# A change to a kernel

A Trainium2 kernel in Tile for eight cores. Each change is traced through the code before it is run; then its result is given, and at the end why.

## The inputs

From the reference program:

~~~python
kernel_name = 'mk_adj_resnorm_d4_adj_r2_09accc'
~~~

The reference program's inputs, by name, type and shape, before any split over the cores:

~~~text
x: bfloat16 [16, 512, 128]
adj: bfloat16 [512, 512]
L0_gnn_node_vec1: bfloat16 [512, 10]
L0_gnn_node_vec2: bfloat16 [10, 512]
L0_gnn_W: bfloat16 [896, 128]
L0_gnn_b: bfloat16 [128]
L1_gnn_W1: bfloat16 [256, 128]
L1_gnn_b1: bfloat16 [256]
L1_gnn_g1: bfloat16 [256]
L1_gnn_be1: bfloat16 [256]
L1_gnn_W2: bfloat16 [128, 256]
L1_gnn_b2: bfloat16 [128]
L1_gnn_g2: bfloat16 [128]
L1_gnn_be2: bfloat16 [128]
L2_gnn_Wg0: bfloat16 [128, 128]
L2_gnn_bg0: bfloat16 [128]
L2_gnn_Wg1: bfloat16 [128, 128]
L2_gnn_bg1: bfloat16 [128]
L2_gnn_Wih: bfloat16 [4, 512, 128]
L2_gnn_Whh: bfloat16 [4, 512, 128]
L2_gnn_bih: bfloat16 [4, 512]
L2_gnn_bhh: bfloat16 [4, 512]
L3_gnn_alpha_train: bfloat16 [512]
L3_gnn_w: bfloat16 [128, 128]
L3_gnn_d: bfloat16 [128]
L3_gnn_fc_in_w: bfloat16 [128, 128]
L3_gnn_fc_in_b: bfloat16 [128]
~~~

## The kernel

This version passes the check below.

~~~python
import math
from contextlib import ExitStack
from concourse import mybir
BF = mybir.dt.bfloat16
F32 = mybir.dt.float32
I32 = mybir.dt.int32
ALU = mybir.AluOpType
ACTF = mybir.ActivationFunctionType
AX = mybir.AxisListType
def input_shard_spec():
    return {"x": (("core_a", "core_b", "hbm"), None, None)}
def kernel(tc, ins, outs):
    nc = tc.nc
    out = outs[0]
    GROUPS = [list(range(8))]
    DT = 1.0 / 8.0
    EPS = 1e-5
    S128 = math.sqrt(128.0)
    V, A, P, TE = nc.vector, nc.scalar, nc.gpsimd, nc.tensor
    mm = nc.tensor.matmul
    GATE = [0, 1, 2, 3]
    with ExitStack() as es:
        sb = es.enter_context(tc.sbuf_pool(name="sb", bufs=1))
        wk = es.enter_context(tc.sbuf_pool(name="wk", bufs=2))
        pp = es.enter_context(tc.psum_pool(name="pp", bufs=1))
        es.enter_context(tc.manual_schedule())
        cnt = [0]
        def T(shape, dt, name):
            return sb.tile(shape, dt, name=name)
        def PS(bank, shape=(128, 512), dt=F32):
            cnt[0] += 1
            return pp.tile(list(shape), dt, name="ps%d" % cnt[0], offset=2048 * bank)
        A_sb = T([128, 4, 512], BF, "A_sb")
        xr = T([128, 2, 4, 128], BF, "xr")
        nv1 = T([128, 4, 10], BF, "nv1")
        nv2 = T([10, 512], BF, "nv2")
        W0 = T([128, 7, 128], BF, "W0")
        W1n = T([128, 2, 128], BF, "W1n")
        W2n = T([128, 256], BF, "W2n")
        Wg0 = T([128, 128], BF, "Wg0")
        Wg1 = T([128, 128], BF, "Wg1")
        Wihn = T([128, 4, 4, 128], BF, "Wihn")
        Whhn = T([128, 3, 4, 128], BF, "Whhn")
        w3 = T([128, 128], BF, "w3")
        fc = T([128, 128], BF, "fc")
        alp = T([128, 4], BF, "alp")
        b8 = T([128, 4, 128], BF, "b8")
        cols = T([128, 12], BF, "cols")
        adjv = ins["adj"].rearrange("(p t) m -> p t m", t=4)
        nc.sync.dma_start(out=nv1[:], in_=ins["L0_gnn_node_vec1"].rearrange("(p t) k -> p t k", t=4))
        nc.scalar.dma_start(out=nv2[:], in_=ins["L0_gnn_node_vec2"][:, :])
        nc.scalar.dma_start(out=alp[:], in_=ins["L3_gnn_alpha_train"].rearrange("(p t) -> p t", t=4))
        nc.sync.dma_start(out=A_sb[:, 0:2, :], in_=adjv[:, 0:2, :])
        nc.scalar.dma_start(out=A_sb[:, 2:4, :], in_=adjv[:, 2:4, :])
        nc.sync.dma_start(out=xr[:], in_=ins["x"].rearrange("b (p t) d -> p b t d", t=4))
        nc.scalar.dma_start(out=W0[:], in_=ins["L0_gnn_W"].rearrange("(k d) o -> d k o", d=128))
        A.preload_act_table_set("natural_log_exp_and_others")
        idn = T([128, 128], BF, "idn")
        ones = T([128, 128], BF, "ones")
        nones = T([128, 1], BF, "nones")
        E4 = T([128, 4, 512], BF, "E4")
        onesw = T([128, 512], BF, "onesw")
        V.memset(idn[:], 0.0)
        V.memset(onesw[:], 1.0)
        V.memset(ones[:], 1.0)
        V.memset(E4[:], 0.0)
        V.memset(nones[:], -1.0)
        V.memset(b8[:], 0.0)
        P.affine_select(out=idn[:], in_=idn[:], compare_op=ALU.not_equal, fill=1.0, base=0,
                        pattern=[[-1, 128]], channel_multiplier=1)
        Cm = T([128, 128], BF, "Cm")
        P.tensor_scalar(Cm[:], idn[:], -1.0 / 128.0, None, ALU.add)
        P.affine_select(out=E4[:], in_=E4[:], compare_op=ALU.not_equal, fill=1.0, base=0,
                        pattern=[[1, 4], [-1, 512]], channel_multiplier=4)
        def col(name, j, n=1):
            nc.sync.dma_start(out=cols[:, j:j + n], in_=ins[name][:].rearrange("(c p) -> p c", p=128))
        col("L0_gnn_b", 0)
        nc.sync.dma_start(out=W1n[:], in_=ins["L1_gnn_W1"].rearrange("(c p) d -> p c d", p=128))
        nc.sync.dma_start(out=W2n[:], in_=ins["L1_gnn_W2"][:, :])
        nc.sync.dma_start(out=w3[:], in_=ins["L3_gnn_w"][:, :])
        col("L3_gnn_d", 9)
        nc.sync.dma_start(out=fc[:], in_=ins["L3_gnn_fc_in_w"][:, :])
        col("L1_gnn_g1", 1, 2)
        col("L1_gnn_be1", 3, 2)
        nc.sync.dma_start(out=Wihn[:], in_=ins["L2_gnn_Wih"].rearrange("q (g m) h -> m q g h", g=4))
        col("L3_gnn_fc_in_b", 10)
        col("L1_gnn_g2", 5)
        col("L1_gnn_be2", 6)
        nc.sync.dma_start(out=Wg0[:], in_=ins["L2_gnn_Wg0"][:, :])
        nc.sync.dma_start(out=Wg1[:], in_=ins["L2_gnn_Wg1"][:, :])
        col("L2_gnn_bg0", 7)
        col("L2_gnn_bg1", 8)
        nc.sync.dma_start(out=b8[0:4], in_=ins["L2_gnn_bih"].rearrange("q (g m) -> g q m", g=4))
        nc.sync.dma_start(out=b8[4:8], in_=ins["L2_gnn_bhh"].rearrange("q (g m) -> g q m", g=4))
        nc.sync.dma_start(out=Whhn[:], in_=ins["L2_gnn_Whh"][1:4].rearrange("q (g m) h -> m q g h", g=4))
        b0c, g1c, be1c, g2c, be2c = cols[:, 0:1], cols[:, 1:3], cols[:, 3:5], cols[:, 5:6], cols[:, 6:7]
        bg0c, bg1c, d3c, fcbc = cols[:, 7:8], cols[:, 8:9], cols[:, 9:10], cols[:, 10:11]
        def bc(ap, n=128):
            return ap.to_broadcast([128, n])
        def rep4(ap, k=4):
            return ap.unsqueeze(1).to_broadcast([ap.shape[0], k, 128])
        def rb(ap):
            return ap.unsqueeze(2).to_broadcast([128, ap.shape[1], 128])
        WihT = T([128, 4, 4, 128], BF, "WihT")
        WhhT = T([128, 3, 4, 128], BF, "WhhT")
        idf = T([128, 128], F32, "idf")
        wTf = T([128, 2, 128], F32, "wTf")
        dcl = T([128, 1], F32, "dcl")
        idc = T([128, 128], F32, "idc")
        M1 = T([128, 128], F32, "M1")
        M2 = T([128, 128], F32, "M2")
        M4 = T([128, 128], F32, "M4")
        Q = T([128, 9, 128], F32, "Q")
        ImM = T([128, 128], F32, "ImM")
        S = T([128, 8, 128], F32, "S")
        Fb = T([128, 9, 128], F32, "Fb")
        G = T([128, 9, 128], BF, "G")
        bin9 = T([128, 9], F32, "bin9")
        Gp = T([128, 9, 128], BF, "Gp")
        Pn = T([128, 4, 512], BF, "Pn")
        P2T = T([128, 4, 512], BF, "P2T")
        P3T = T([128, 4, 512], BF, "P3T")
        alf = T([128, 4], F32, "alf")
        ind = T([128, 4, 256], BF, "ind")
        icol = T([128, 4], BF, "icol")
        Dg0 = T([128, 128], BF, "Dg0")
        ale = T([128, 4], F32, "ale")
        m1c = T([128, 4], F32, "m1c")
        alcb = T([128, 4], BF, "alcb")
        PT = T([128, 4, 512], BF, "PT")
        tmpP = T([128, 4, 512], BF, "tmpP")
        SH = 0.125
        CB = [float(math.comb(8, a)) for a in range(9)]
        def f_tr(W, D, q, bank, eng):
            p = PS(bank, (128, 4, 128), BF)
            for s in range(4):
                TE.transpose(p[:, s, :], W[:, q, GATE[s], :], idn[:])
            return lambda e=eng: e(out=D[:, q], in_=p[:])
        def f_c0():
            P.memset(m1c[:], -1.0)
            P.tensor_copy(out=idf[:], in_=idn[:])
            P.tensor_scalar(idc[:], idf[:], 1.0 - DT, None, ALU.mult)
            P.tensor_scalar(Q[:, 0, :], idf[:], -1.0 / 128.0, None, ALU.add)
            P.tensor_scalar(S[:, 7, :], Q[:, 0, :], DT, None, ALU.mult)
            for a in range(9):
                P.memset(bin9[:, a:a + 1], CB[a] / (128.0 * SH))
        def f_m2():
            p = PS(2, (128, 128))
            mm(p[:], lhsT=wTf[:, 1, :], rhs=wTf[:, 0, :], start=True, stop=True)
            V.scalar_tensor_tensor(out=M1[:], in0=p[:], scalar=DT, in1=idc[:], op0=ALU.mult, op1=ALU.add)
        def f_a():
            p = PS(3, (128, 2, 128))
            mm(p[:, 0, :], lhsT=M1[:], rhs=Q[:, 0, :], start=True, stop=True, skip_group_check=True)
            mm(p[:, 1, :], lhsT=M1[:], rhs=M1[:], start=True, stop=True, skip_group_check=True)
            A.copy(out=Q[:, 1, :], in_=p[:, 0, :])
            A.copy(out=M2[:], in_=p[:, 1, :])
        def f_b():
            p = PS(0, (128, 3, 128))
            mm(p[:, 0:2, :], lhsT=M2[:], rhs=Q[:, 0:2, :], start=True, stop=True, skip_group_check=True)
            mm(p[:, 2, :], lhsT=M2[:], rhs=M2[:], start=True, stop=True, skip_group_check=True)
            A.copy(out=Q[:, 2:4, :], in_=p[:, 0:2, :])
            A.copy(out=M4[:], in_=p[:, 2, :])
        def f_c():
            p = PS(0, (128, 4, 128))
            mm(p[:], lhsT=M4[:], rhs=Q[:, 0:4, :], start=True, stop=True)
            return lambda: A.copy(out=Q[:, 4:8, :], in_=p[:])
        def f_d(bank):
            p = PS(bank, (128, 128))
            mm(p[:], lhsT=M4[:], rhs=Q[:, 4, :], start=True, stop=True)
            return lambda: V.tensor_copy(out=Q[:, 8, :], in_=p[:])
        def f_S(a, bank):
            p = PS(bank, (128, 128))
            mm(p[:], lhsT=ImM[:], rhs=S[:, a, :], start=True, stop=True)
            def ev():
                V.scalar_tensor_tensor(out=S[:, a - 1, :], in0=Q[:, 8 - a, :], scalar=DT * CB[a], in1=p[:],
                                       op0=ALU.mult, op1=ALU.add)
                if a == 1:
                    P.tensor_add(out=S[:, 0, :], in0=S[:, 0, :], in1=Q[:, 0, :])
            return ev
        def f_F(i, bank):
            p = PS(bank, (128, 3, 128))
            mm(p[:], lhsT=fc[:], rhs=Qb[:, 3 * i:3 * i + 3, :], start=True, stop=True)
            return lambda eng: eng(out=Fb[:, 3 * i:3 * i + 3, :], in_=p[:])
        def f_G(a):
            if a == 8:
                P.tensor_copy(out=G[:, 8, :], in_=Fb[:, 0, :])
            else:
                P.tensor_scalar(Fb[:, 8 - a, :], Fb[:, 8 - a, :], CB[a], None, ALU.mult)
                P.tensor_add(out=G[:, a, :], in0=Fb[:, 8 - a, :], in1=S[:, a, :])
        betc = T([128, 9], BF, "betc")
        Qb = T([128, 9, 128], BF, "Qb")
        def f_B0(bank):
            p = PS(bank, (128, 9))
            for k in range(9):
                mm(p[:, k:k + 1], lhsT=Qb[:, k, :], rhs=fcbc, start=True, stop=True, skip_group_check=True)
            return lambda: V.tensor_mul(out=betc[:], in0=p[:], in1=bin9[:])
        def f_Gp(i, bank):
            p = PS(bank, (128, 3, 128))
            mm(p[:], lhsT=Cm[:], rhs=G[:, 3 * i:3 * i + 3, :], start=True, stop=False, skip_group_check=True)
            for j in range(3):
                k = 8 - 3 * i - j
                mm(p[:, j, :], lhsT=bc(betc[:, k:k + 1]), rhs=idn[:], start=False, stop=(j == 2),
                   skip_group_check=True)
            return lambda eng: eng(out=Gp[:, 3 * i:3 * i + 3, :], in_=p[:])
        def f_P(dst, src, u, bank, ks=(0, 1, 2, 3), p=None):
            if p is None:
                p = PS(bank)
            for t in ks:
                mm(p[:], lhsT=Pn[:, t, u::4], rhs=src[:, t, :], start=(t == 0), stop=(t == 3))
            if ks[-1] < 3:
                return p
            return lambda eng: eng(out=dst[:, u, :], in_=p[:])
        def f_al():
            P.tensor_scalar(ale[:], ale[:], 1.0, None, ALU.add)
            P.tensor_tensor(out=alf[:], in0=ale[:], in1=m1c[:], op=ALU.pow)
            P.tensor_scalar(alf[:], alf[:], 0.5 * DT, None, ALU.mult)
            P.tensor_copy(out=alcb[:], in_=alf[:])
        def f_ind():
            P.tensor_add(out=icol[:], in0=idn[:, 0:4], in1=idn[:, 4:8])
            for s in range(4):
                P.tensor_copy(out=ind[:, s, :], in_=bc(icol[:, GATE[s]:GATE[s] + 1], 256))
            P.tensor_mul(out=Dg0[:], in0=idn[:], in1=bc(bg0c))
        def f_PT0(u):
            (P if u < 2 else V).tensor_sub(out=tmpP[:, u, :], in0=AT[:, u, :], in1=E4[:, u, :])
        def f_PT(u):
            P.tensor_mul(out=PT[:, u, :], in0=tmpP[:, u, :], in1=al_bc[:])
        def warm(bank, n, w=512):
            p = PS(bank)
            for _ in range(n):
                mm(p[:, 0:w], lhsT=onesw[:, 0:128], rhs=onesw[:, 0:w], start=True, stop=True)
        A.activation(ale[:], alp[:], ACTF.Exp, scale=-1.0)
        f_c0()
        warm(7, 5, 384)
        nv1T = T([10, 4, 128], BF, "nv1T")
        p = PS(0, (128, 4, 128), BF)
        for t in range(4):
            TE.transpose(p[0:10, t, :], nv1[:, t, :], idn[:])
        V.tensor_copy(out=nv1T[:], in_=p[0:10])
        warm(7, 3, 256)
        mx = T([128, 4], F32, "mx")
        nmx = T([128, 4], F32, "nmx")
        ssum = T([128, 4], F32, "ssum")
        zs = []
        for t in range(4):
            p = PS(1 + t)
            mm(p[:], lhsT=nv1T[:, t, :], rhs=nv2[:], start=True, stop=True)
            z = T([128, 512], F32, "z%d" % t)
            V.tensor_scalar(z[:], p[:], 0.0, 0.0, ALU.max, ALU.max, accum_out=mx[:, t:t + 1])
            V.tensor_scalar(nmx[:, t:t + 1], mx[:, t:t + 1], -1.0, None, ALU.mult)
            zs.append(z)
        def expo(t):
            e = wk.tile([128, 512], BF, name="e")
            A.activation(e[:], zs[t][:], ACTF.Exp, bias=nmx[:, t:t + 1], accum_out=ssum[:, t:t + 1])
        AT = T([128, 4, 512], BF, "AT")
        pA = [PS(b, (128, 4, 128), BF) for b in (5, 6, 7, 0)]
        for t in range(4):
            for u in range(4):
                TE.transpose(pA[u][:, t, :], A_sb[:, t, u::4], idn[:])
        def evA(eng, u):
            eng(out=AT[:, u, :].rearrange("q (p t) -> q t p", t=4), in_=pA[u][:])
        expo(0)
        expo(1)
        evA(A.copy, 0)
        expo(2)
        evA(A.copy, 1)
        expo(3)
        evA(V.tensor_copy, 2)
        evA(V.tensor_copy, 3)
        xT = T([128, 2, 512], BF, "xT")
        p = PS(1, (128, 2, 4, 128), BF)
        for b in range(2):
            for t in range(4):
                TE.transpose(p[:, b, t, :], xr[:, b, t, :], idn[:])
        A.copy(out=xT[:, 0, :].rearrange("q (p t) -> q t p", t=4), in_=p[:, 0])
        pxT = p
        def bcast(cl, name, bank, eng):
            p = PS(bank)
            for t in range(4):
                mm(p[:], lhsT=bc(cl[:, t:t + 1]), rhs=E4[:, t, :], start=(t == 0), stop=(t == 3))
            r = T([128, 512], BF, name)
            eng(out=r[:], in_=p[:])
            return r
        wt = T([128, 5, 128], F32, "wt")
        P.tensor_add(out=wt[:, 0, :], in0=W0[:, 0, :], in1=idn[:])
        P.tensor_add(out=wt[:, 1:3, :], in0=W0[:, 1:3, :], in1=W0[:, 3:5, :])
        P.tensor_copy(out=wt[:, 3:5, :], in_=W0[:, 5:7, :])
        dj = T([128, 4, 128], BF, "dj")
        for t in range(4):
            P.tensor_mul(out=dj[:, t, :], in0=A_sb[:, t, t::4], in1=idn[:])
        P.tensor_scalar(dcl[:], d3c, 0.0, 1.0, ALU.max, ALU.min)
        wm = T([128, 5], F32, "wm")
        V.tensor_reduce(out=wm[:], in_=wt[:], op=ALU.add, axis=AX.X)
        V.tensor_scalar(wm[:], wm[:], -1.0 / 128.0, None, ALU.mult)
        Wc = T([128, 5, 128], BF, "Wc")
        P.tensor_tensor(out=Wc[:], in0=wt[:], in1=rb(wm[:]), op=ALU.add)
        AE = T([128, 4, 512], BF, "AE")
        for u in range(3):
            P.tensor_add(out=AE[:, u, :], in0=AT[:, u, :], in1=E4[:, u, :])
        rs = T([128, 4], F32, "rs")
        V.reciprocal(rs[:], ssum[:])
        a4 = T([128, 4], BF, "a4")
        V.tensor_mul(out=a4[:], in0=ssum[:], in1=rs[:])
        V.tensor_copy(out=xT[:, 1, :].rearrange("q (p t) -> q t p", t=4), in_=pxT[:, 1])
        s_bc = T([128, 512], BF, "s_bc")
        p = PS(2)
        for u in range(4):
            mm(p[:], lhsT=ones[:], rhs=AT[:, u, :], start=(u == 0), stop=(u == 3))
        A.copy(out=s_bc[:], in_=p[:])
        pd = PS(4, (128, 4))
        for t in range(4):
            for u in range(4):
                mm(pd[:, t:t + 1], lhsT=AT[:, u, t::4], rhs=ones[:, 0:1], start=(u == 0), stop=False)
            for u in range(4):
                mm(pd[:, t:t + 1], lhsT=A_sb[:, u, t::4], rhs=ones[:, 0:1], start=False, stop=False)
            mm(pd[:, t:t + 1], lhsT=dj[:, t, :], rhs=nones[:], start=False, stop=True)
        a_bc = bcast(a4, "a_bc", 3, A.copy)
        p_m1 = PS(1, (128, 128), BF)
        TE.transpose(p_m1[:], w3[:], idn[:])
        lnd = T([128, 4], F32, "lnd")
        dinv = T([128, 4], F32, "dinv")
        dinvb = T([128, 4], BF, "dinvb")
        A.activation(lnd[:], pd[:], ACTF.Ln, bias=1.0)
        A.activation(dinvb[:], lnd[:], ACTF.Exp, scale=-0.5)
        A.activation(dinv[:], lnd[:], ACTF.Exp, scale=-0.5)
        A.copy(out=wTf[:, 0, :], in_=p_m1[:])
        A.mul(wTf[:, 1, :], p_m1[:], dcl[:, 0:1])
        scl = T([128, 4, 2, 512], BF, "scl")
        for b in range(2):
            V.tensor_mul(out=scl[:, 0, b], in0=xT[:, b], in1=s_bc[:])
            V.tensor_mul(out=scl[:, 1, b], in0=scl[:, 0, b], in1=s_bc[:])
        f_PT0(2)
        f_PT0(3)
        for b in range(2):
            V.tensor_mul(out=scl[:, 2, b], in0=xT[:, b], in1=a_bc[:])
            V.tensor_mul(out=scl[:, 3, b], in0=scl[:, 2, b], in1=a_bc[:])
            if b == 0:
                V.tensor_add(out=AE[:, 3, :], in0=AT[:, 3, :], in1=E4[:, 3, :])
        x1 = T([128, 2, 4, 128], BF, "x1")
        x1d = T([128, 2, 4, 128], BF, "x1d")
        pl0 = [PS(5, (128, 4, 128)), PS(6, (128, 4, 128))]
        for b in range(2):
            mm(pl0[b][:], lhsT=bc(b0c), rhs=rep4(Cm[:]), start=True, stop=False, skip_group_check=True)
        def l0mm(b, ks):
            for k in ks:
                for t in range(4):
                    src = xT[:, b, t::4] if k == 0 else scl[:, k - 1, b, t::4]
                    mm(pl0[b][:, t, :], lhsT=src, rhs=Wc[:, k, :], start=False, stop=(t == 3 and k == 4),
                       skip_group_check=True)
        l0mm(0, (0,))
        l0mm(1, (0,))
        di_bc = bcast(dinvb, "di_bc", 7, A.copy)
        l0mm(0, (1, 2, 3, 4))
        l0mm(1, (1, 2, 3, 4))
        AH = T([128, 4, 512], BF, "AH")
        for u in (2, 3):
            P.tensor_mul(out=AH[:, u, :], in0=AE[:, u, :], in1=di_bc[:])
        V.tensor_mul(out=AH[:, 0:2, :], in0=AE[:, 0:2, :], in1=di_bc[:].unsqueeze(1).to_broadcast([128, 2, 512]))
        f_m2()
        P.tensor_sub(out=ImM[:], in0=idf[:], in1=M1[:])
        f_ind()
        f_al()
        W12T = T([128, 4, 128], BF, "W12T")
        p = PS(0, (128, 4, 128), BF)
        for j, s in enumerate([W1n[:, 0, :], W1n[:, 1, :], W2n[:, 0:128], W2n[:, 128:256]]):
            TE.transpose(p[:, j, :], s, idn[:])
        pW12 = p
        def sumsq(p, n, eng, name):
            if eng is A:
                ss = T([128, n], F32, "ss" + name)
                for t in range(n):
                    j2 = wk.tile([128, 128], BF, name="j2a")
                    A.activation(j2[:], p[:, t, :], ACTF.Square, accum_out=ss[:, t:t + 1])
                return ss[:], 1.0 / 128.0
            st = T([128, n, 6], F32, "st" + name)
            mv = T([128, n, 2], F32, "mv" + name)
            for t in range(n):
                V.bn_stats(out=st[:, t, :], in_=p[:, t, :])
            for t in range(n):
                V.bn_aggr(out=mv[:, t, :], in_=st[:, t, :])
            return mv[:, :, 1], 1.0
        def rstd_act(r, ss, scale, n, name):
            l = wk.tile([128, n], F32, name="ln" + name)
            A.activation(l[:], ss, ACTF.Ln, scale=scale, bias=EPS)
            A.activation(r, l[:], ACTF.Exp, scale=-0.5)
        r0 = [T([128, 4], F32, "rl0_%d" % b) for b in range(2)]
        rd0 = [T([128, 4], F32, "rdl0_%d" % b) for b in range(2)]
        ss = [sumsq(pl0[0], 4, A, "l0"), sumsq(pl0[1], 4, V, "l0")]
        for b in range(2):
            rstd_act(r0[b][:], *ss[b], 4, "l0%d" % b)
            V.tensor_mul(out=rd0[b][:], in0=r0[b][:], in1=dinv[:])
            V.tensor_tensor(out=x1d[:, b], in0=pl0[b][:], in1=rb(rd0[b][:]), op=ALU.mult)
        A.copy(out=W12T[:], in_=pW12[:])
        f_a()
        warm(1, 4)
        snd1 = T([128, 2, 3], F32, "snd1")
        snd2 = T([128, 1, 3], F32, "snd2")
        P.memset(snd1[:], 1.0)
        P.memset(snd2[:], 1.0)
        for u in range(2):
            f_PT0(u)
        agT = T([128, 2, 512], BF, "agT")
        pag = [PS(7), PS(0)]
        h1p = {}
        st1 = T([128, 2, 2, 6], F32, "st1")
        def agg1(b, us):
            for u in us:
                mm(pag[b][:], lhsT=x1d[:, b, u, :], rhs=AH[:, u, :], start=(u == 0), stop=(u == 3))
        def w1mm(b):
            for c in range(2):
                p = PS(3 + 2 * b + c)
                mm(p[:], lhsT=W12T[:, c, :], rhs=agT[:, b, :], start=True, stop=True)
                V.bn_stats(out=st1[:, c, b, :], in_=p[:])
                h1p[b, c] = p
        for b in range(2):
            V.tensor_tensor(out=x1[:, b], in0=pl0[b][:], in1=rb(r0[b][:]), op=ALU.mult)
        agg1(0, range(4))
        A.copy(out=agT[:, 0, :], in_=pag[0][:])
        agg1(1, range(3))
        w1mm(0)
        agg1(1, (3,))
        A.copy(out=agT[:, 1, :], in_=pag[1][:])
        evS = f_S(7, 1)
        w1mm(1)
        for c in range(2):
            V.bn_aggr(out=snd1[:, c, 1:3], in_=st1[:, c, :, :])
        def send(snd, n, name):
            rcv = T([128, 8, n, 3], F32, name)
            with tc.collective(replica_groups=GROUPS, shared_outs=[rcv[:]], sems=1) as cc:
                inc = cc.remote_dma_broadcast_einops(rcv[:].rearrange("p r c k -> p r (c k)"),
                                                     snd[:].rearrange("p c k -> p (c k)"),
                                                     remote_sem=cc.sems[0], repeat="R p f -> S p R f")
                cc.wait_inc(cc.sems[0], inc, acquire=[rcv[:]])
            return rcv
        def bn_scale(rcv, n, gam, bet, name, mid):
            mv = T([128, n, 2], F32, name + "mv")
            for c in range(n):
                V.bn_aggr(out=mv[:, c, :], in_=rcv[:, :, c, :])
            mid()
            rstd = T([128, n], F32, name + "r")
            l = T([128, n], F32, name + "l")
            A.activation(l[:], mv[:, :, 1], ACTF.Ln, bias=EPS)
            A.activation(rstd[:], l[:], ACTF.Exp, scale=-0.5)
            sc = T([128, n], F32, name + "sc")
            nsc = T([128, n], F32, name + "nsc")
            sh = T([128, n], F32, name + "sh")
            V.scalar_tensor_tensor(out=nsc[:], in0=rstd[:], scalar=-1.0, in1=gam, op0=ALU.mult, op1=ALU.mult)
            V.tensor_mul(out=sc[:], in0=rstd[:], in1=gam)
            for c in range(n):
                V.scalar_tensor_tensor(out=sh[:, c:c + 1], in0=mv[:, c, 0:1], scalar=nsc[:, c:c + 1],
                                       in1=bet[:, c:c + 1], op0=ALU.mult, op1=ALU.add)
            return sc, sh
        for t in range(4):
            P.tensor_sub(out=A_sb[:, t, t::4], in0=A_sb[:, t, t::4], in1=idn[:])
        rcv1 = send(snd1, 2, "rcv1")
        def f_Pn(t, eng):
            if eng is A:
                A.mul(Pn[:, t, :], A_sb[:, t, :], alf[:, t:t + 1])
            else:
                V.tensor_scalar(Pn[:, t, :], A_sb[:, t, :], alf[:, t:t + 1], None, ALU.mult)
        evS()
        al_bc = bcast(alcb, "al_bc", 2, A.copy)
        for u in range(4):
            f_PT(u)
        evt1 = f_tr(Wihn, WihT, 1, 7, A.copy)
        f_b()
        evt1()
        f_Pn(0, V)
        f_Pn(1, V)
        evt = f_tr(Wihn, WihT, 2, 0, V.tensor_copy)
        evS = f_S(6, 7)
        def mid1():
            evt()
            evS()
        sc1, sh1 = bn_scale(rcv1, 2, g1c, be1c, "e1", mid1)
        P.tensor_copy(out=Qb[:, 0:4], in_=Q[:, 0:4])
        fc_ev = f_c()
        oT = T([128, 2, 512], BF, "oT")
        st2 = T([128, 2, 6], F32, "st2")
        hh = T([128, 2, 2, 512], BF, "hh")
        hl = T([128, 2, 512], BF, "hl")
        po = [PS(7), PS(1)]
        for b in range(2):
            A.activation(hh[:, b, 0, :], h1p[b, 0][:], ACTF.Relu, bias=sh1[:, 0:1], scale=sc1[:, 0:1])
            V.tensor_scalar(hl[:, b, :], h1p[b, 1][:], sc1[:, 1:2], sh1[:, 1:2], ALU.mult, ALU.add)
            V.tensor_scalar(hh[:, b, 1, :], hl[:, b, :], 0.0, None, ALU.max)
            for c in range(2):
                mm(po[b][:], lhsT=W12T[:, 2 + c, :], rhs=hh[:, b, c, :], start=(c == 0), stop=(c == 1))
        fc_ev()
        f_Pn(2, A)
        f_Pn(3, A)
        evS = f_S(5, 0)
        for b in range(2):
            V.bn_stats(out=st2[:, b, :], in_=po[b][:])
            A.copy(out=oT[:, b, :], in_=po[b][:])
        V.bn_aggr(out=snd2[:, 0, 1:3], in_=st2[:])
        rcv2 = send(snd2, 1, "rcv2")
        evS()
        px2a = [PS(3, (128, 2, 128)), PS(7, (128, 2, 128))]
        px2b = PS(2, (128, 4, 128))
        for h in range(2):
            mm(px2a[h][:], lhsT=idn[:], rhs=x1[:, 0, 2 * h:2 * h + 2], start=True, stop=False, skip_group_check=True)
        mm(px2b[:], lhsT=idn[:], rhs=x1[:, 1], start=True, stop=False, skip_group_check=True)
        evS = f_S(4, 0)
        evt0 = f_tr(Wihn, WihT, 0, 1, A.copy)
        evP = [f_P(P2T, PT, 0, 4)]
        pP = f_P(P2T, PT, 1, 5, (0, 1))
        evt0()
        P.tensor_copy(out=Qb[:, 4:8], in_=Q[:, 4:8])
        def mid2():
            evS()
        sc2, sh2 = bn_scale(rcv2, 1, g2c, be2c, "e2", mid2)
        SC = T([128, 128], BF, "SC")
        DC = T([128, 128], BF, "DC")
        V.tensor_scalar(SC[:], Cm[:], sc2[:, 0:1], None, ALU.mult)
        V.tensor_scalar(DC[:], Cm[:], sh2[:, 0:1], None, ALU.mult)
        evP[0](A.copy)
        x2 = T([128, 2, 4, 128], BF, "x2")
        for t in range(4):
            mm(px2a[t // 2][:, t % 2, :], lhsT=oT[:, 0, t::4], rhs=SC[:], start=False, stop=False,
               skip_group_check=True)
        for h in range(2):
            mm(px2a[h][:], lhsT=ones[:], rhs=rep4(DC[:], 2), start=False, stop=True, skip_group_check=True)
        for t in range(4):
            mm(px2b[:, t, :], lhsT=oT[:, 1, t::4], rhs=SC[:], start=False, stop=False, skip_group_check=True)
        mm(px2b[:], lhsT=ones[:], rhs=rep4(DC[:]), start=False, stop=True, skip_group_check=True)
        evP.append(f_P(P2T, PT, 1, 5, (2, 3), pP))
        evS = f_S(3, 0)
        evd = f_d(1)
        ev0 = f_F(0, 6)
        st2x = T([128, 8, 6], F32, "st2x")
        mv2x = T([128, 8, 2], F32, "mv2x")
        r2x = T([128, 8], F32, "r2x")
        mh = T([128, 4], F32, "mh")
        P.memset(mh[:], -0.5)
        for t in range(2):
            j2 = wk.tile([128, 128], BF, name="j2a")
            A.activation(j2[:], px2a[0][:, t, :], ACTF.Square, scale=1.0 / S128, accum_out=mv2x[:, t, 1:2])
            V.bn_stats(out=st2x[:, 2 + t, :], in_=px2a[1][:, t, :])
        for t in (2, 3):
            V.bn_aggr(out=mv2x[:, t, :], in_=st2x[:, t, :])
        l2x = T([128, 4], F32, "l2x")
        A.activation(l2x[:], mv2x[:, 0:4, 1], ACTF.Ln, bias=EPS)
        A.activation(r2x[:, 0:4], l2x[:], ACTF.Exp, scale=-0.5)
        A.preload_act_table_set("sigmoid_and_others")
        for h in range(2):
            sl = slice(2 * h, 2 * h + 2)
            V.tensor_tensor(out=x2[:, 0, sl], in0=px2a[h][:], in1=rb(r2x[:, sl]), op=ALU.mult)
        for t in range(4):
            V.bn_stats(out=st2x[:, 4 + t, :], in_=px2b[:, t, :])
        for t in range(4):
            V.bn_aggr(out=mv2x[:, 4 + t, :], in_=st2x[:, 4 + t, :])
        evd()
        evS()
        P.tensor_scalar(l2x[:], mv2x[:, 4:8, 1], EPS, None, ALU.add)
        P.tensor_tensor(out=r2x[:, 4:8], in0=l2x[:], in1=mh[:], op=ALU.pow)
        VC = V.tensor_copy
        hT = T([128, 2, 512], BF, "hT")
        HB = T([128, 2, 512], BF, "HB")
        ag = T([128, 2, 512], BF, "ag")
        h1 = T([128, 2, 512], BF, "h1")
        gr = T([128, 2, 4, 128], BF, "gr")
        gp = {}
        def ev_v(dst, src, relu):
            V.tensor_scalar(dst, src, 0.0, None, ALU.max) if relu else VC(out=dst, in_=src)
        def ev_a(dst, src, relu):
            A.activation(dst, src, ACTF.Relu if relu else ACTF.Copy)
        HF = (slice(0, 256), slice(256, 512))
        def g1h(h, bank):
            p = PS(bank, (128, 256))
            for u in range(4):
                mm(p[:], lhsT=x2[:, 0, u, :], rhs=AT[:, u, HF[h]], start=(u == 0), stop=(u == 3))
            (ev_v if h else ev_a)(ag[:, 0, HF[h]], p[:], False)
        def g2p(h, bank):
            p = PS(bank, (128, 256))
            gp["g2", h] = p
            mm(p[:], lhsT=Dg0[:], rhs=s_bc[:, HF[h]], start=True, stop=False)
        def g2h(h):
            p = gp["g2", h]
            mm(p[:], lhsT=Wg0[:], rhs=ag[:, 0, HF[h]], start=False, stop=True)
            (ev_v if h else ev_a)(h1[:, 0, HF[h]], p[:], True)
        def g3p(h, bank):
            p = PS(bank, (128, 2, 128))
            gp["g3", h] = p
            mm(p[:], lhsT=bc(bg1c), rhs=rep4(idn[:], 2), start=True, stop=False, skip_group_check=True)
        def g3h(h):
            p = gp["g3", h]
            for t in range(2):
                mm(p[:, t, :], lhsT=h1[:, 0, 2 * h + t::4], rhs=Wg1[:], start=False, stop=(t == 1),
                   skip_group_check=True)
            (ev_v if h else ev_a)(gr[:, 0, 2 * h:2 * h + 2], p[:], False)
        def g4h(h, bank):
            p = PS(bank, (128, 256))
            for u in range(4):
                mm(p[:], lhsT=gr[:, 0, u, :], rhs=AT[:, u, HF[h]], start=(u == 0), stop=(u == 3))
            (ev_v if h else ev_a)(hT[:, 0, HF[h]], p[:], True)
        def g1(us, bank, ev=None):
            if us[0] == 0:
                gp[1] = PS(bank)
            for u in us:
                mm(gp[1][:], lhsT=x2[:, 1, u, :], rhs=AT[:, u, :], start=(u == 0), stop=(u == 3))
            if us[-1] == 3:
                ev(ag[:, 1, :], gp[1][:], False)
        def g2(bank, ev):
            p = PS(bank)
            mm(p[:], lhsT=Dg0[:], rhs=s_bc[:], start=True, stop=False)
            mm(p[:], lhsT=Wg0[:], rhs=ag[:, 1, :], start=False, stop=True)
            ev(h1[:, 1, :], p[:], True)
        def g3(bank, ev):
            p = PS(bank, (128, 4, 128))
            mm(p[:], lhsT=bc(bg1c), rhs=rep4(idn[:]), start=True, stop=False, skip_group_check=True)
            for t in range(4):
                mm(p[:, t, :], lhsT=h1[:, 1, t::4], rhs=Wg1[:], start=False, stop=(t == 3), skip_group_check=True)
            ev(gr[:, 1], p[:], False)
        def g4(bank, ev):
            p = PS(bank)
            for u in range(4):
                mm(p[:], lhsT=gr[:, 1, u, :], rhs=AT[:, u, :], start=(u == 0), stop=(u == 3))
            ev(hT[:, 1, :], p[:], True)
        units = []
        for b in range(2):
            us = []
            for half in range(2):
                sl = slice(256 * half, 256 * half + 256)
                us.append(dict(q=0, k=0, n=256, x=hT[:, b, sl], dst=HB[:, b, sl], last=True))
            for q, n, e in ((1, 256, 512), (2, 170, 510), (3, 128, 512)):
                for k in range(q + 1):
                    us.append(dict(q=q, k=k, n=n, x=HB[:, b, k:e:q + 1], dst=HB[:, b, q:e:q + 1], last=(k == q)))
            units.append(us)
        NU = len(units[0])
        def slots(k):
            return ((0, 0), (1, 1), (2, 2), (3, 3)) if k else ((0, 0), (1, 3), (2, 2))
        def pre(b, i):
            if i >= NU:
                return
            u = units[b][i]
            n, q, k = u["n"], u["q"], u["k"]
            if q < 3:
                g = PS(4 * b + 2 * (i % 2), (128, 4, 256))
            else:
                g = PS(4 * b + 2 + i % 2, (128, 4, 128))
            u["g"] = g
            if k:
                parts = ((slice(0, 4), slice(0, 4)),) if q == 3 else ((slice(0, 2), slice(0, 2)), (slice(2, 4), slice(2, 4)))
            elif q == 3:
                parts = ((slice(0, 2), slice(0, 4, 3)), (slice(2, 3), slice(2, 3)))
            else:
                parts = ((slice(0, 2), slice(0, 4, 3)), (slice(2, 3), slice(2, 3)))
            for m, (d, s) in enumerate(parts):
                mm(g[:, d, 0:n], lhsT=b8[:, q, :], rhs=ind[:, s, 0:n], start=(m == 0 or q < 3), stop=False,
                   skip_group_check=True)
            if k > 0:
                for j, w in slots(k):
                    mm(g[:, j, 0:n], lhsT=WihT[:, q, w, :], rhs=u["x"], start=False, stop=False, skip_group_check=True)
        def rec(b, i):
            u = units[b][i]
            g, n, q, k = u["g"], u["n"], u["q"], u["k"]
            for j, w in slots(k):
                if k:
                    mm(g[:, j, 0:n], lhsT=WhhT[:, q - 1, w, :], rhs=units[b][i - 1]["h"], start=False,
                       stop=True, skip_group_check=True)
                else:
                    mm(g[:, j, 0:n], lhsT=WihT[:, q, w, :], rhs=u["x"], start=False, stop=True, skip_group_check=True)
        def gates(b, i):
            u = units[b][i]
            g, n, k = u["g"], u["n"], u["k"]
            gt = wk.tile([128, 256], BF, name="gt%d" % b)
            sg = wk.tile([128, 3, 256], BF, name="sg%d" % b)
            u["o"] = sg[:, 2 if k else 1, 0:n]
            A.activation(sg[:, 0:2, 0:n], g[:, 0:2, 0:n], ACTF.Sigmoid)
            A.activation(gt[:, 0:n], g[:, 2, 0:n], ACTF.Tanh)
            c = wk.tile([128, 256], BF, name="c%d" % b)
            u["c"] = c
            if k:
                fcv = wk.tile([128, 256], BF, name="fc%d" % b)
                V.tensor_mul(out=fcv[:, 0:n], in0=sg[:, 1, 0:n], in1=units[b][i - 1]["c"][:, 0:n])
                V.tensor_mul(out=c[:, 0:n], in0=sg[:, 0, 0:n], in1=gt[:, 0:n])
                V.tensor_add(out=c[:, 0:n], in0=c[:, 0:n], in1=fcv[:, 0:n])
            else:
                V.tensor_mul(out=c[:, 0:n], in0=sg[:, 0, 0:n], in1=gt[:, 0:n])
        def outp(b, i):
            u = units[b][i]
            g, n = u["g"], u["n"]
            if u["k"]:
                A.activation(u["o"], g[:, 3, 0:n], ACTF.Sigmoid)
            tcn = wk.tile([128, 256], BF, name="tc%d" % b)
            A.activation(tcn[:, 0:n], u["c"][:, 0:n], ACTF.Tanh)
            if u["last"]:
                V.tensor_mul(out=u["dst"], in0=u["o"], in1=tcn[:, 0:n])
            else:
                h = wk.tile([128, 256], BF, name="h%d" % b)
                V.tensor_mul(out=h[:, 0:n], in0=u["o"], in1=tcn[:, 0:n])
                u["h"] = h[:, 0:n]
        x3 = T([128, 2, 4, 128], BF, "x3")
        x3T = T([128, 2, 4, 128], BF, "x3T")
        st3 = T([128, 2, 4, 6], F32, "st3")
        mv3 = T([128, 2, 4, 2], F32, "mv3")
        ve3 = T([128, 2, 4], F32, "ve3")
        r3 = T([128, 2, 4], F32, "r3")
        p3 = {}
        def l_mm(b, ts, bank):
            p = PS(bank, (128, len(ts), 128))
            for i, t in enumerate(ts):
                p3[b, t] = p[:, i, :]
                mm(p[:, i, :], lhsT=idn[:], rhs=x2[:, b, t, :], start=(i == 0), stop=False, skip_group_check=True)
                mm(p[:, i, :], lhsT=HB[:, b, t::4], rhs=Cm[:], start=False, stop=(i == len(ts) - 1),
                   skip_group_check=True)
        def l_st(b, ts):
            for t in ts:
                V.bn_stats(out=st3[:, b, t, :], in_=p3[b, t])
        def l_ag(b, ts):
            for t in ts:
                V.bn_aggr(out=mv3[:, b, t, :], in_=st3[:, b, t, :])
            sl = slice(ts[0], ts[-1] + 1)
            P.tensor_scalar(ve3[:, b, sl], mv3[:, b, sl, 1], EPS, None, ALU.add)
            P.tensor_tensor(out=r3[:, b, sl], in0=ve3[:, b, sl], in1=mh[:, 0:len(ts)], op=ALU.pow)
        def l_no(b, ts):
            for t in ts:
                V.tensor_scalar(x3[:, b, t, :], p3[b, t], r3[:, b, t:t + 1], SH, ALU.mult, ALU.add)
        def l_tr(b, ts, bank, eng):
            p = PS(bank, (128, len(ts), 128), BF)
            for i, t in enumerate(ts):
                TE.transpose(p[:, i, :], x3[:, b, t, :], idn[:])
            return lambda e=eng: e(out=x3T[:, b, ts[0]:ts[-1] + 1, :], in_=p[:])
        fin = T([128, 2, 4, 128], BF, "fin")
        every = T([128, 8, 2, 4, 128], BF, "every")
        outv = out.rearrange("(r b) (p t) d -> b p r t d", b=2, t=4)
        Zs = {}
        yT = T([128, 2, 2, 512], BF, "yT")
        yp = {}
        hp = {}
        def y_mm(b, us, banks, js=(0, 1)):
            for j in js:
                M = (PT, P2T)[j]
                if us[0] == 0:
                    yp[b, j] = PS(banks[j])
                for u in us:
                    mm(yp[b, j][:], lhsT=x3[:, b, u, :], rhs=M[:, u, :], start=(u == 0), stop=(u == 3))
        def y_ev(b, j, eng):
            eng(out=yT[:, b, j, :], in_=yp[b, j][:])
        def h_g(b, s, banks):
            ps = [PS(k, (128, 2, 128)) for k in banks]
            hp[b, s] = ps
            for j in range(3):
                for t in range(4):
                    lhsT = x3T[:, b, t, :] if j == 0 else yT[:, b, j - 1, t::4]
                    mm(ps[t // 2][:, t % 2, :], lhsT=lhsT, rhs=Gp[:, s + j, :], start=(j == 0 and t % 2 == 0),
                       stop=(s == 6 and j == 2 and t % 2 == 1), skip_group_check=True)
        def h_p(b, s):
            ps = hp[b, s]
            order = [(u, t) for u in (0, 1) for t in range(4)]
            order += [(u, t) for t in range(4) for u in (2, 3)]
            for u, t in order:
                mm(ps[t // 2][:, t % 2, :], lhsT=P3T[:, u, t::4], rhs=Zs[b][:, u, :], start=False,
                   stop=(u == 3 and t % 2 == 1), skip_group_check=True)
        def h_ev(b, s):
            Z = wk.tile([128, 4, 128], BF, name="Z%d" % b)
            A.copy(out=Z[:, 0:2, :], in_=hp[b, s][0][:])
            VC(out=Z[:, 2:4, :], in_=hp[b, s][1][:])
            Zs[b] = Z
        def final_st(b):
            ps = hp[b, 0]
            return [sumsq(ps[0], 2, A, "f0%d" % b), sumsq(ps[1], 2, V, "f1%d" % b)]
        def final(b, ss):
            ps = hp[b, 0]
            for h in range(2):
                rf = T([128, 2], F32, "rf%d%d" % (b, h))
                rstd_act(rf[:], *ss[h], 2, "f%d" % h)
                V.tensor_tensor(out=fin[:, b, 2 * h:2 * h + 2, :], in0=ps[h][:], in1=rb(rf[:]), op=ALU.mult)
            with tc.collective(replica_groups=GROUPS, shared_outs=[every[:, :, b]], sems=1) as cc:
                inc = cc.remote_dma_broadcast_einops(every[:, :, b].rearrange("p r t d -> p r (t d)"),
                                                     fin[:, b].rearrange("p t d -> p (t d)"),
                                                     remote_sem=cc.sems[0], repeat="R p f -> S p R f")
                cc.wait_inc(cc.sems[0], inc, acquire=[every[:, :, b]])
            for hf in range(2):
                rr = slice(4 * hf, 4 * hf + 4)
                (nc.sync if hf == 0 or b == 0 else nc.scalar).dma_start(out=outv[b][:, rr], in_=every[:, rr, b])
        T012, T3 = (0, 1, 2), (3,)
        R4 = (0, 1, 2, 3)
        P.tensor_copy(out=Qb[:, 8], in_=Q[:, 8])
        g1h(0, 3)
        evP[1](A.copy)
        evS = f_S(2, 0)
        g1h(1, 7)
        g2p(0, 4)
        g2p(1, 5)
        evS()
        ev0(A.copy)
        ev1 = f_F(1, 6)
        evP2 = f_P(P2T, PT, 2, 1)
        g2h(0)
        g2h(1)
        V.tensor_tensor(out=x2[:, 1], in0=px2b[:], in1=rb(r2x[:, 4:8]), op=ALU.mult)
        evP2(A.copy)
        ev1(A.copy)
        for a in range(8, 3, -1):
            f_G(a)
        g3p(0, 3)
        g3p(1, 7)
        pre(0, 0)
        g3h(0)
        g3h(1)
        g1((0, 1), 6)
        pre(0, 1)
        g4h(0, 4)
        g4h(1, 5)
        rec(0, 0)
        g1((2, 3), 6, ev_v)
        rec(0, 1)
        gates(0, 0)
        gates(0, 1)
        evP3 = f_P(P2T, PT, 3, 7)
        outp(0, 0)
        outp(0, 1)
        g2(6, ev_a)
        evP3(VC)
        evt0 = f_tr(Whhn, WhhT, 0, 4, VC)
        pre(0, 2)
        evt0()
        rec(0, 2)
        gates(0, 2)
        g3(6, ev_a)
        pre(0, 3)
        evS = f_S(1, 7)
        ev2 = f_F(2, 4)
        outp(0, 2)
        evS()
        ev2(VC)
        for a in range(3, -1, -1):
            f_G(a)
        rec(0, 3)
        gates(0, 3)
        g4(6, ev_a)
        evt1 = f_tr(Whhn, WhhT, 1, 7, VC)
        evB0 = f_B0(5)
        outp(0, 3)
        evt1()
        evB0()
        evt2 = f_tr(Whhn, WhhT, 2, 5, A.copy)
        evt2()
        pre(0, 4)
        pre(1, 0)
        rec(1, 0)
        gates(1, 0)
        evt3 = f_tr(Wihn, WihT, 3, 7, VC)
        rec(0, 4)
        gates(0, 4)
        pre(0, 5)
        evt3()
        pre(1, 1)
        rec(1, 1)
        outp(1, 0)
        outp(0, 4)
        gates(1, 1)
        pP3 = {}
        for i in range(5, NU):
            j = i - 3
            rec(0, i)
            gates(0, i)
            if i == 5:
                outp(1, 1)
                pre(1, 2)
            rec(1, j)
            gates(1, j)
            pre(0, i + 1)
            pre(1, j + 1)
            evg = []
            if i == 7:
                evg.append(f_Gp(2, 1))
                pP3[0] = f_P(P3T, P2T, 0, 0, (0, 1))
            if i == 8:
                l_mm(0, T012, 1)
                evg.append(f_P(P3T, P2T, 0, 0, (2, 3), pP3[0]))
            if i == 9:
                pP3[1] = f_P(P3T, P2T, 1, 0, (0, 1))
            if i == 10:
                evg.append(f_P(P3T, P2T, 1, 0, (2, 3), pP3[1]))
                l_no(0, T012)
                ev = l_tr(0, T012, 1, A.copy)
                l_mm(1, T012, 5)
            outp(0, i)
            outp(1, j)
            if i == 8:
                l_st(0, T012)
            if i == 9:
                l_ag(0, T012)
            for e in evg:
                e(VC)
        ev()
        l_mm(0, T3, 2)
        l_st(0, T3)
        l_ag(0, T3)
        rec(1, 8)
        gates(1, 8)
        pre(1, 9)
        evg = f_Gp(1, 4)
        pP3[2] = f_P(P3T, P2T, 2, 0, (0, 1))
        y_mm(0, T012, (3, 1), (0,))
        l_st(1, T012)
        outp(1, 8)
        l_ag(1, T012)
        evg(A.copy)
        l_no(0, T3)
        rec(1, 9)
        gates(1, 9)
        pre(1, 10)
        evP = f_P(P3T, P2T, 2, 0, (2, 3), pP3[2])
        y_mm(0, T012, (3, 1), (1,))
        ev = l_tr(0, T3, 2, A.copy)
        outp(1, 9)
        ev()
        evP(VC)
        l_no(1, T012)
        y_mm(0, T3, (3, 1))
        rec(1, 10)
        gates(1, 10)
        y_ev(0, 0, A.copy)
        y_ev(0, 1, VC)
        evg = f_Gp(0, 4)
        evP = f_P(P3T, P2T, 3, 0)
        h_g(0, 6, (2, 7))
        outp(1, 10)
        A.preload_act_table_set("natural_log_exp_and_others")
        evP(VC)
        h_ev(0, 6)
        evg(A.copy)
        h_g(0, 3, (1, 3))
        l_mm(1, T3, 6)
        l_st(1, T3)
        l_ag(1, T3)
        ev = l_tr(1, T012, 5, A.copy)
        ev()
        h_p(0, 3)
        y_mm(1, T012, (0, 4))
        l_no(1, T3)
        h_ev(0, 3)
        y_mm(1, T3, (0, 4))
        ev = l_tr(1, T3, 5, A.copy)
        ev()
        y_ev(1, 0, A.copy)
        y_ev(1, 1, VC)
        h_g(0, 0, (2, 7))
        h_g(1, 6, (1, 3))
        h_p(0, 0)
        h_ev(1, 6)
        ss = final_st(0)
        h_g(1, 3, (5, 6))
        h_p(1, 3)
        final(0, ss)
        h_ev(1, 3)
        h_g(1, 0, (0, 4))
        h_p(1, 0)
        final(1, final_st(1))
~~~

## The check

Each version is built for the chip and then run in the instruction-level simulator with its race detector on. The run must end, and the outputs must be finite and agree with the reference within bounds. A version can fail by a data race, a semaphore race, a deadlock, NaN or inf, wrong values, a read of memory that it has not written, or a refusal by the build. The simulator fills memory that was never written with NaN and refuses most reads of bytes that still belong to an earlier tile. Tile gives a tile its slot at its first write; tiles of one tag take their slots in the order in which the code first writes them, while other ready work may be reordered; a deadlock over slots is found when the kernel is built. The race detector takes semaphore waits and drains, with what follows from them, as order. Queue order serves between TensorE's matmuls and transposes, except in the row-tile case below; on another engine it does not order a compute instruction's write after an earlier compute instruction's read, whatever the distance. It also counts as data races, when nothing orders them, two engines on one PSUM bank and 32-partition quadrant, reads included; two matmuls from different row tiles of one tiling mode into one bank and quadrant; and two Pool instructions in which different Q7 cores both read or both write the same 16 partitions, the cores being counted from each operand's start partition. A wait on an engine's compute instruction covers its earlier compute instructions. Most reads of SBUF or PSUM bytes last written under another tensor's name are refused, padding included.

## Change 1, to the kernel above

~~~diff
--- before.py
+++ after.py
@@ -158,8 +158,10 @@
             p = PS(0, (128, 3, 128))
             mm(p[:, 0:2, :], lhsT=M2[:], rhs=Q[:, 0:2, :], start=True, stop=True, skip_group_check=True)
             mm(p[:, 2, :], lhsT=M2[:], rhs=M2[:], start=True, stop=True, skip_group_check=True)
-            A.copy(out=Q[:, 2:4, :], in_=p[:, 0:2, :])
-            A.copy(out=M4[:], in_=p[:, 2, :])
+            def ev():
+                A.copy(out=Q[:, 2:4, :], in_=p[:, 0:2, :])
+                A.copy(out=M4[:], in_=p[:, 2, :])
+            return ev
         def f_c():
             p = PS(0, (128, 4, 128))
             mm(p[:], lhsT=M4[:], rhs=Q[:, 0:4, :], start=True, stop=True)
@@ -449,31 +451,32 @@
                 V.scalar_tensor_tensor(out=sh[:, c:c + 1], in0=mv[:, c, 0:1], scalar=nsc[:, c:c + 1],
                                        in1=bet[:, c:c + 1], op0=ALU.mult, op1=ALU.add)
             return sc, sh
-        for t in range(4):
+        for t in range(2):
             P.tensor_sub(out=A_sb[:, t, t::4], in0=A_sb[:, t, t::4], in1=idn[:])
         rcv1 = send(snd1, 2, "rcv1")
+        for t in range(2, 4):
+            P.tensor_sub(out=A_sb[:, t, t::4], in0=A_sb[:, t, t::4], in1=idn[:])
         def f_Pn(t, eng):
             if eng is A:
                 A.mul(Pn[:, t, :], A_sb[:, t, :], alf[:, t:t + 1])
             else:
                 V.tensor_scalar(Pn[:, t, :], A_sb[:, t, :], alf[:, t:t + 1], None, ALU.mult)
         evS()
+        evt1 = f_tr(Wihn, WihT, 1, 7, A.copy)
+        evt1()
         al_bc = bcast(alcb, "al_bc", 2, A.copy)
         for u in range(4):
             f_PT(u)
-        evt1 = f_tr(Wihn, WihT, 1, 7, A.copy)
-        f_b()
-        evt1()
+        evS = f_S(6, 7)
+        evb = f_b()
+        evt = f_tr(Wihn, WihT, 2, 2, A.copy)
         f_Pn(0, V)
         f_Pn(1, V)
-        evt = f_tr(Wihn, WihT, 2, 0, V.tensor_copy)
-        evS = f_S(6, 7)
         def mid1():
-            evt()
             evS()
         sc1, sh1 = bn_scale(rcv1, 2, g1c, be1c, "e1", mid1)
+        evb()
         P.tensor_copy(out=Qb[:, 0:4], in_=Q[:, 0:4])
-        fc_ev = f_c()
         oT = T([128, 2, 512], BF, "oT")
         st2 = T([128, 2, 6], F32, "st2")
         hh = T([128, 2, 2, 512], BF, "hh")
@@ -485,6 +488,9 @@
             V.tensor_scalar(hh[:, b, 1, :], hl[:, b, :], 0.0, None, ALU.max)
             for c in range(2):
                 mm(po[b][:], lhsT=W12T[:, 2 + c, :], rhs=hh[:, b, c, :], start=(c == 0), stop=(c == 1))
+            if b == 0:
+                fc_ev = f_c()
+                evt()
         fc_ev()
         f_Pn(2, A)
         f_Pn(3, A)
@@ -496,15 +502,14 @@
         rcv2 = send(snd2, 1, "rcv2")
         evS()
         px2a = [PS(3, (128, 2, 128)), PS(7, (128, 2, 128))]
-        px2b = PS(2, (128, 4, 128))
+        px2b = PS(5, (128, 4, 128))
         for h in range(2):
             mm(px2a[h][:], lhsT=idn[:], rhs=x1[:, 0, 2 * h:2 * h + 2], start=True, stop=False, skip_group_check=True)
         mm(px2b[:], lhsT=idn[:], rhs=x1[:, 1], start=True, stop=False, skip_group_check=True)
         evS = f_S(4, 0)
         evt0 = f_tr(Wihn, WihT, 0, 1, A.copy)
         evP = [f_P(P2T, PT, 0, 4)]
-        pP = f_P(P2T, PT, 1, 5, (0, 1))
-        evt0()
+        pP = f_P(P2T, PT, 1, 2, (0, 1))
         P.tensor_copy(out=Qb[:, 4:8], in_=Q[:, 4:8])
         def mid2():
             evS()
@@ -513,6 +518,7 @@
         DC = T([128, 128], BF, "DC")
         V.tensor_scalar(SC[:], Cm[:], sc2[:, 0:1], None, ALU.mult)
         V.tensor_scalar(DC[:], Cm[:], sh2[:, 0:1], None, ALU.mult)
+        evt0()
         evP[0](A.copy)
         x2 = T([128, 2, 4, 128], BF, "x2")
         for t in range(4):
@@ -523,10 +529,10 @@
         for t in range(4):
             mm(px2b[:, t, :], lhsT=oT[:, 1, t::4], rhs=SC[:], start=False, stop=False, skip_group_check=True)
         mm(px2b[:], lhsT=ones[:], rhs=rep4(DC[:]), start=False, stop=True, skip_group_check=True)
-        evP.append(f_P(P2T, PT, 1, 5, (2, 3), pP))
+        evP.append(f_P(P2T, PT, 1, 2, (2, 3), pP))
         evS = f_S(3, 0)
         evd = f_d(1)
-        ev0 = f_F(0, 6)
+        pP = f_P(P2T, PT, 2, 6, (0, 1))
         st2x = T([128, 8, 6], F32, "st2x")
         mv2x = T([128, 8, 2], F32, "mv2x")
         r2x = T([128, 8], F32, "r2x")
@@ -677,11 +683,15 @@
                 V.tensor_add(out=c[:, 0:n], in0=c[:, 0:n], in1=fcv[:, 0:n])
             else:
                 V.tensor_mul(out=c[:, 0:n], in0=sg[:, 0, 0:n], in1=gt[:, 0:n])
+        def osig(b, i):
+            u = units[b][i]
+            if u["k"] and "od" not in u:
+                u["od"] = True
+                A.activation(u["o"], u["g"][:, 3, 0:u["n"]], ACTF.Sigmoid)
         def outp(b, i):
             u = units[b][i]
             g, n = u["g"], u["n"]
-            if u["k"]:
-                A.activation(u["o"], g[:, 3, 0:n], ACTF.Sigmoid)
+            osig(b, i)
             tcn = wk.tile([128, 256], BF, name="tc%d" % b)
             A.activation(tcn[:, 0:n], u["c"][:, 0:n], ACTF.Tanh)
             if u["last"]:
@@ -778,25 +788,18 @@
         R4 = (0, 1, 2, 3)
         P.tensor_copy(out=Qb[:, 8], in_=Q[:, 8])
         g1h(0, 3)
-        evP[1](A.copy)
-        evS = f_S(2, 0)
         g1h(1, 7)
         g2p(0, 4)
-        g2p(1, 5)
-        evS()
-        ev0(A.copy)
-        ev1 = f_F(1, 6)
-        evP2 = f_P(P2T, PT, 2, 1)
+        g2p(1, 2)
+        evP[1](A.copy)
         g2h(0)
         g2h(1)
+        evP2 = f_P(P2T, PT, 2, 6, (2, 3), pP)
+        pre(0, 0)
         V.tensor_tensor(out=x2[:, 1], in0=px2b[:], in1=rb(r2x[:, 4:8]), op=ALU.mult)
         evP2(A.copy)
-        ev1(A.copy)
-        for a in range(8, 3, -1):
-            f_G(a)
         g3p(0, 3)
         g3p(1, 7)
-        pre(0, 0)
         g3h(0)
         g3h(1)
         g1((0, 1), 6)
@@ -808,48 +811,58 @@
         rec(0, 1)
         gates(0, 0)
         gates(0, 1)
-        evP3 = f_P(P2T, PT, 3, 7)
+        ev0 = f_F(0, 7)
+        ev1 = f_F(1, 4)
+        evS = f_S(2, 5)
         outp(0, 0)
         outp(0, 1)
         g2(6, ev_a)
-        evP3(VC)
-        evt0 = f_tr(Whhn, WhhT, 0, 4, VC)
+        evS()
+        ev0(VC)
+        ev1(VC)
+        for a in range(8, 2, -1):
+            if a != 3:
+                f_G(a)
+        evt0 = f_tr(Whhn, WhhT, 0, 5, VC)
         pre(0, 2)
         evt0()
         rec(0, 2)
         gates(0, 2)
         g3(6, ev_a)
         pre(0, 3)
-        evS = f_S(1, 7)
+        evS = f_S(1, 5)
         ev2 = f_F(2, 4)
+        evP3 = f_P(P2T, PT, 3, 7)
         outp(0, 2)
         evS()
         ev2(VC)
         for a in range(3, -1, -1):
             f_G(a)
         rec(0, 3)
+        evB0 = f_B0(5)
         gates(0, 3)
+        osig(0, 3)
+        evP3(A.copy)
         g4(6, ev_a)
-        evt1 = f_tr(Whhn, WhhT, 1, 7, VC)
-        evB0 = f_B0(5)
+        evt1 = f_tr(Whhn, WhhT, 1, 4, VC)
         outp(0, 3)
+        evB0()
         evt1()
-        evB0()
-        evt2 = f_tr(Whhn, WhhT, 2, 5, A.copy)
-        evt2()
+        evt3 = f_tr(Wihn, WihT, 3, 7, VC)
+        evt3()
         pre(0, 4)
         pre(1, 0)
         rec(1, 0)
         gates(1, 0)
-        evt3 = f_tr(Wihn, WihT, 3, 7, VC)
         rec(0, 4)
         gates(0, 4)
         pre(0, 5)
-        evt3()
+        outp(1, 0)
+        outp(0, 4)
+        evt2 = f_tr(Whhn, WhhT, 2, 7, VC)
+        evt2()
         pre(1, 1)
         rec(1, 1)
-        outp(1, 0)
-        outp(0, 4)
         gates(1, 1)
         pP3 = {}
         for i in range(5, NU):
~~~

### Trace

1. The hunks, in order.
   - f_b returns an `ev` closure that does the copies bank 0 -> Q[:,2:4] and M4.
   - A_sb diagonal subtraction is split two and two around send 1.
   - After send 1: f_tr(Wih 1, bank 7) and its copy move ahead of al_bc (bank 2). Then come `evS = f_S(6, 7)`, `evb = f_b()` (bank 0) and f_tr(Wih 2, bank 2, A.copy). mid1 calls only `evS()`, and `evb()` follows bn_scale.
   - f_c (bank 0) and `evt()` move into the b == 0 trip.
   - px2b goes from bank 2 to 5; P2T row 1 goes from bank 5 to 2; evt0 moves after SC/DC.
   - f_F(0) leaves bank 6, and P2T row 2 takes it, split in two.
   - osig is split out of outp.
   - The tail is reordered: g2p(1,2), evP[1] after it, pre(0,0) earlier, f_F 0/1/2 on 7/4/4, f_S(2) and f_S(1) on 5, f_B0 on 5, the f_tr calls on 5, 4, 7, 7, and the f_G ranges.

2. A_sb split. Does any f_Pn read a diagonal before its subtraction? f_Pn(0) and f_Pn(1) read t = 0, 1, subtracted before send. f_Pn(2) and f_Pn(3) come after fc_ev, and the second loop `for t in range(2, 4)` sits right after send. The pd matmuls that need the unsubtracted A_sb are earlier. No fault here.

3. Banks 7 and 2 after send 1. Bank 7 held pag[0], read by `A.copy(out=agT[:, 0, :], ...)`. f_tr(1) then uses it and evt1() reads it at once, then f_S(6,7) takes it. Bank 2: al_bc is evacuated inside bcast, then f_tr(2) writes 4*128*2 = 1 KiB there. Each earlier reader is issued before the new writer.

4. f_b now hands its evacuation out. Who reads Q[:,2:4] and M4 before `evb()`? The writers of Q are:
   - f_c0: Q[:,0].
   - f_a: `A.copy(out=Q[:, 1, :], ...)`.
   - f_b's ev: Q[:,2:4].
   - f_c: Q[:,4:8].
   - f_d: Q[:,8].
   
   Nothing else writes slice 2.

5. The readers by index. f_S's ev does `in0=Q[:, 8 - a, :]` into `S[:, a - 1, :]`.
   - First call, a = 7: reads Q[:,1], written by f_a long before, and writes S[:,6]. This is the evS() that stands before evt1.
   - Second call, a = 6: reads Q[:,2], writes S[:,5]. Here evS is rebound to f_S(6,7), and mid1 calls it.
   - Later, a = 5 reads Q[:,3], called after send 2 and so after evb.

6. When does mid1 run? bn_scale calls `mid()` after its bn_aggr loop and before the Ln activation. The line is `sc1, sh1 = bn_scale(rcv1, 2, g1c, be1c, "e1", mid1)`, and `evb()` is the next statement. So in program order the VectorE scalar_tensor_tensor for a = 6 is traced while Q[:,2] has no writer. The old code ran f_b, copies included, before bn_scale; the change carried them past it.

7. Could dependency tracking rescue it? Tile orders a read after writes traced earlier. The evb write comes later in the trace, so it becomes a write after the read: the ScalarE copy waits for the VectorE read. The read therefore precedes the write on every schedule. Q is a bufs=1 tile with its own name, so slice 2 has no earlier owner; its bytes were never written and hold the NaN fill. Left to run on, S[:,5] = DT*CB[6]*NaN + p is NaN, and f_S(5) spreads it to S[:,4], then G.

8. Remaining places. f_c reads M4 and Q[:,0:4]; it is issued in the b = 0 trip, after evb, and bank 0's f_b tile is read by then. `Qb[:, 0:4]` also comes after evb. po[0] on bank 7 follows evS(), and po[1] on bank 1 follows f_S(7)'s evacuation. These close.

9. px2b on bank 5: h1p[1,0] was read by the b = 1 Relu before it. P2T row 1 on bank 2: `evt()` ran in the b = 0 trip. P2T row 2 on bank 6: h1p[1,1] was read by hl.

10. Bank 2 in the tail is a second question: `g2p(1, 2)` writes a new tile on bank 2, while the P2T row 1 tile there is read only by `evP[1](A.copy)` one line later. If allocation waits for the old tile's release, TensorE waits for that copy, which needs only earlier matmuls, so no engine cycle appears. If overlap follows trace order, the copy would read bytes under another tile's name. The printed lines do not say which applies under manual_schedule. Either way this comes later than step 6.

11. Double-bank gate tiles: 4*256*4 = 4 KiB. pre(0,0) takes banks 0-1 after evd and evS. pre(0,1) takes 2-3 after g2h(1) and g3h(0). pre(1,0) takes 4-5 after evt1() and evB0(). pre(1,1) takes 6-7 after g4 and evt2(). Each is clear.

12. f_G: the first loop runs 8, 7, 6, 5, 4 (3 is skipped) with Fb[0..4] from f_F(0) and f_F(1); the second runs 3..0 after ev2. osig's "od" key prevents a second sigmoid. WhhT[2] and WihT[3] are filled before the q = 3 units.

13. Weighing. The read of Q[:,2] in mid1, before its only writer evb, is certain on every schedule and met first in the run. It should surface as a read of unwritten memory; the NaN it carries is the other possible label. The bank 2 order in step 10 is less sure. The forecast is failure by an unwritten read.

Verdict before the run: it reads memory that it has not written, or goes out of bounds (chance of passing: 3 in 100).

### Result

The version read memory that it had not written, or went out of bounds.

~~~text
concourse.bass_interp.WorkerFailure: Worker process crashed during simulation: 1 (exit code 1), 2 (exit code 1), 3 (exit code 1), 5 (exit code 1), 6 (exit code 1), 8 (exit code 1)
Worker 1 raised RuntimeError: Attempt to read data for sbuf tensor Q_176 (id: 37) accessed memory that's uninitialized
(The other workers' errors are in this exception's `raised`, and on stderr.)
~~~

## Trying a fix

Step 6 found this fault: the uninitialized sbuf tensor Q_176 in the message is Q, read at slice 2 by mid1's `evS()` ahead of `evb()`. A repair must trace `evS()` after `evb()`; placing both behind bn_scale keeps the later evacuation that the change wanted.

~~~diff
--- before.py
+++ after.py
@@ -473,8 +473,7 @@
         f_Pn(0, V)
         f_Pn(1, V)
-        def mid1():
-            evS()
-        sc1, sh1 = bn_scale(rcv1, 2, g1c, be1c, "e1", mid1)
+        sc1, sh1 = bn_scale(rcv1, 2, g1c, be1c, "e1", lambda: None)
         evb()
+        evS()
         P.tensor_copy(out=Qb[:, 0:4], in_=Q[:, 0:4])
         oT = T([128, 2, 512], BF, "oT")
~~~

The a = 6 evacuation now reads Q[:, 2] after its writer, and still precedes `f_S(5, 0)` and the po[0] matmuls on bank 7. No tile or byte is added. The remaining risk is `g2p(1, 2)` before `evP[1](A.copy)`: Tile makes a first write wait for the last use of the earlier tile on its bytes, and that copy needs only earlier matmuls, so a pass is likely. Chance of passing: 85 in 100.

The patched version passed the check.

The pass confirms that the read of Q[:, 2] was the fault and that no second one lay behind it in this check; the patched version was not run on a chip. The patch cures the fault by tracing the read after its writer. It gives up the a = 6 evacuation inside bn_scale, between the bn_aggr loop and the Ln. Calling `evb()` before `evS()` inside mid1 would also order them, but was not run.

## Why change 1 failed

The deciding rule is that, among the accesses to one tile, Tile orders an access only behind those traced before it, together with the check's refusal of a read of unwritten bytes. In the passing kernel both copies stood inside `f_b()`, which was called before `bn_scale`, so the writer was traced first.

A chip would be harmed too: by the code, S[:,5] would be formed from leftover SBUF bytes, and f_S(5) would carry that into S[:,4] and G.

The trace in hindsight. The forecast was right. Steps 5 to 7 decided it and hold.

Step 7's account of NaN spreading was conditional ("Left to run on"), and the run stopped at the read, as step 13 expected.

Step 10 stayed open on whether `g2p(1, 2)` before `evP[1](A.copy)` is safe on bank 2. It is: of tiles placed by offset that overlap, Tile keeps the first writes in program order, and each waits for the last use of the earlier tiles on its bytes. The patched version keeps those lines and passed.

To carry over. When a helper's evacuation copy is turned into a returned closure, list every reader of the slices it writes, including those inside callbacks such as mid1, and check that the closure is called before each reader that needs the new values.
